# A change to a kernel

A Trainium2 kernel in raw Bass. Each change is traced through the code before it is run; then its result is given, and at the end why.

## The inputs

From the reference program:

~~~python
kernel_name = 'mk_adaln_ffn_d1_seqx_r4_a46738'
_drawn_inputs = setup_inputs
def setup_inputs(seed: int=0):
    np.random.seed(seed)
    _w = jnp.asarray
    def _rec_inputs():
        import jax
        import jax.numpy as jnp
        _rk = jax.random.key(seed)
        x = -7.109e-05 + 0.9999 * jax.random.normal(jax.random.fold_in(_rk, 1), (32, 64, 512), jnp.float32)
        _lenS = 64 - jax.random.randint(jax.random.fold_in(_rk, 7), (32,), 0, max(1, 64 // 4) + 1, jnp.int32)
        _lenS2 = 64 - jax.random.randint(jax.random.fold_in(_rk, 8), (32,), 0, max(1, 64 // 4) + 1, jnp.int32)
        itok_B_1_198 = jax.random.randint(jax.random.fold_in(_rk, 11), (32,), 1, 199, jnp.int32)
        return (x, itok_B_1_198)
    x, itok_B_1_198 = _rec_inputs()
    def _L0_cond_setup():
        import jax, jax.numpy as jnp
        import numpy as np
        B, C, T = (128, 64, 512)
        S, D = (200, 64)
        key = jax.random.key(seed)
        k1, k2, k3 = jax.random.split(key, 3)
        x = jax.random.normal(k1, (B, C, T), dtype=jnp.float32)
        conditions = jax.random.randint(k2, (B,), 0, S, dtype=jnp.int64)
        weights = jax.random.normal(k3, (S, C, D), dtype=jnp.float32) / jnp.sqrt(jnp.float32(C))
        return {'x': x, 'conditions': conditions, 'weights': weights}
    _L0_cond_all = _L0_cond_setup()
    _L0_cond_in = {k: v for k, v in _L0_cond_all.items() if k in ('weights',)}
    del _L0_cond_all
    def _L0_ffn_setup():
        import jax, jax.numpy as jnp
        import numpy as np
        B, S, D = (4, 512, 512)
        E, F, K = (8, 256, 2)
        SF = 256
        EPS = 1e-06
        def _rmsnorm(x, w, eps=EPS):
            var = jnp.mean(x * x, axis=-1, keepdims=True)
            return x * jax.lax.rsqrt(var + eps) * w
        key = jax.random.key(seed)
        ks = jax.random.split(key, 9)
        g = lambda k, shape, scale: jax.random.normal(k, shape, jnp.float32) * scale
        return {'x': g(ks[0], (B, S, D), 1.0), 'rms_weight': jnp.ones((D,), jnp.float32), 'router_w': g(ks[1], (D, E), 0.02), 'w_gate': g(ks[2], (E, D, F), 0.02), 'w_up': g(ks[3], (E, D, F), 0.02), 'w_down': g(ks[4], (E, F, D), 0.02), 'sw_gate': g(ks[5], (D, SF), 0.02), 'sw_up': g(ks[6], (D, SF), 0.02), 'sw_down': g(ks[7], (SF, D), 0.02)}
    _L0_ffn_all = _L0_ffn_setup()
    _L0_ffn_in = {k: v for k, v in _L0_ffn_all.items() if k in ('rms_weight', 'router_w', 'w_gate', 'w_up', 'w_down', 'sw_gate', 'sw_up', 'sw_down')}
    del _L0_ffn_all
    return {'x': x, 'itok_B_1_198': itok_B_1_198, 'L0_cond_weights': _L0_cond_in['weights'], 'L0_ffn_rms_weight': _L0_ffn_in['rms_weight'], 'L0_ffn_router_w': _L0_ffn_in['router_w'], 'L0_ffn_w_gate': _L0_ffn_in['w_gate'], 'L0_ffn_w_up': _L0_ffn_in['w_up'], 'L0_ffn_w_down': _L0_ffn_in['w_down'], 'L0_ffn_sw_gate': _L0_ffn_in['sw_gate'], 'L0_ffn_sw_up': _L0_ffn_in['sw_up'], 'L0_ffn_sw_down': _L0_ffn_in['sw_down']}
def setup_inputs(seed=0):
    import zlib
    import numpy as np
    out = dict(_drawn_inputs(seed))
    spreads = {'L0_ffn_rms_weight': (1.0, 0.6)}
    factors = {}
    for name, (base, spread) in spreads.items():
        noise = np.random.default_rng([zlib.crc32(name.encode()), seed]).standard_normal(out[name].shape)
        drawn = base * np.exp(spread * noise) if base else spread * noise
        out[name] = jnp.asarray(drawn.astype(out[name].dtype))
    for name, factor in factors.items():
        out[name] = (out[name] * factor).astype(out[name].dtype)
    return out
~~~

## The kernel

This version passes the check below. Parts that the changes do not touch are left out, as marked.

~~~python
from contextlib import ExitStack
import concourse.bass as bass
from concourse import mybir
from concourse.bass import IndirectOffsetOnAxis
ALU = mybir.AluOpType
ACT = mybir.ActivationFunctionType
F32 = mybir.dt.float32
F16 = mybir.dt.float16
I32 = mybir.dt.int32
U32 = mybir.dt.uint32
AX = mybir.AxisListType
P = 128
EPS = 1e-6
H_SHIFT = 11
W_SHIFT = 14
A_SHIFT = 14
EXPONENT = 0x7F800000
RSQRT_SEED = 0x5F3759DF
TINY = 1e-30
HUGE = 1e36
PARTS = ((0, 0), (0, 1), (1, 0))
def adaln_moe_kernel(nc, x, cond, cond_w, rms_w, router_w, w_gate, w_up, w_down, s_gate, s_up, s_down, out):
    B, C, D = x.shape
    S = cond_w.shape[0]
    E, F = w_gate.shape[0], w_gate.shape[2]
    TOP = 2
    NE = E + 1
    NT = B * C // P
    PB = P // C
    ST = 3
    NP = NT // 2
    DC, FC = D // P, F // P
    GU, DN = DC * 2 * F, FC * D
    WE = GU + DN
    NR = TOP * NT + E - 1
    SA = NT // 2
    R0, R1 = SA, SA + NR
    N = NT + NR
    UNROLLED = R0 + 2
    COMBINE_LAG = 4
# ... lines 41 to 44 left out
    h_rows = nc.dram_tensor("h_rows", (NT * P, D), F32).ap()
    odd_T = nc.dram_tensor("odd_T", (NP * P, 2 * D), F16).ap()
    y_routed = nc.dram_tensor("y_routed", (NR * P, D), F32).ap()
    base = nc.dram_tensor("base", (NP * P, D), F32).ap()
    with ExitStack() as ctx:
        def sb(name, shape, dt=F32):
            return ctx.enter_context(nc.sbuf_tensor(name, shape, dt))
        def psum(name):
            return ctx.enter_context(nc.psum_tensor(name, [P, D], F32))
        def sem(name):
            return ctx.enter_context(nc.semaphore(name))
        W_all = sb("W", [P, NE * 2 * WE + NP // 2 * D * 2], F16)
        W = W_all[:, 0:NE * 2 * WE].rearrange("p (e l w) -> p e l w", e=NE, l=2)
# ... lines 58 to 60 left out
        y_mine = Wf[:, WE:WE + TOP * NT * D].rearrange("p (n k d) -> p n k d", n=NT, k=TOP)
        y_last = Wf[:, WE + TOP * NT * D:WE + (TOP * NT + NP) * D].rearrange("p (j d) -> p j d", d=D)
# ... lines 63 to 65 left out
        sums_early = stage[:, 0:2, :].rearrange("p s w -> p (s w)").rearrange("p (j k d) -> p j k d", k=2, d=D)
        sums_late = h[:, :, :].rearrange("p (j k) d -> p j k d", k=2)
        JE = 2 * WE // (2 * D)
        oddT = sb("oddT", [P, 2, D], F16)
        rows = sb("rows", [P, 2, D])
        rowsT = sb("rowsT", [P, 2, 2, D], F16)
# ... lines 72 to 114 left out
        top = sb("top", [P, TOP, NT])
        tsum = sb("tsum", [P, NT])
        sel = sb("sel", [P, NT, E], F16)
        before = sb("before", [P, P], F16)
# ... lines 119 to 140 left out
        is_e = sb("is_e", [P, NR, E])
        by_e = down_scaled[:, 0:2 * NR * E].rearrange("p (m t e) -> p m t e", m=2, t=NR)
        step_unscale = sb("step_unscale", [P, 2, N])
        amax = sb("amax", [P, 2])
        q = sb("q", [P, N])
        r = sb("r", [P, N])
        y_scale = sb("y_scale", [P, N])
        pG = [psum("pG0"), psum("pG1")]
        pY = [psum("pY0"), psum("pY1")]
        pH = [psum("pH0"), psum("pH1")]
        pT = [psum("pT0"), psum("pT1")]
        pC = [pG[1], pY[1], pT[0], pT[1]]
        pLogits = pH[0][:, 0:2 * E]
        pRank = pY[1][:, 0:NT * E]
        pCount = pY[1][:, NT * E:NT * E + E]
        pRows = pY[1][:, 0:NR]
        small_loaded = sem("small_loaded")
        x_loaded = [sem(f"x_loaded{g}") for g in range(3)]
# ... lines 159 to 182 left out
        wscale_ready = sem("wscale_ready")
        gu_hi_ready = sem("gu_hi_ready")
        dn_hi_ready = sem("dn_hi_ready")
        gu_lo_ready = sem("gu_lo_ready")
        dn_scaled = sem("dn_scaled")
        dn_lo_ready = sem("dn_lo_ready")
        exp_in = sem("exp_in")
        exp_out = sem("exp_out")
        sel_ready = sem("sel_ready")
        rank_ready = sem("rank_ready")
        rank_taken = sem("rank_taken")
        places_ready = sem("places_ready")
        steps_marked = sem("steps_marked")
        step_hots_ready = sem("step_hots_ready")
        row_hots_ready = sem("row_hots_ready")
        inverse_ready = sem("inverse_ready")
        rows_table = sem("rows_table")
        step_tables = sem("step_tables")
        rows_loaded = [sem("rows_loaded0"), sem("rows_loaded1")]
        gathered = [sem("gathered0"), sem("gathered1")]
        rowsT_ready = sem("rowsT_ready")
        rhi_ready = sem("rhi_ready")
        rlo_ready = sem("rlo_ready")
        gu_ready = sem("gu_ready")
        silu_ready = sem("silu_ready")
        a_ready = sem("a_ready")
        row_scales = sem("row_scales")
        as_ready = sem("as_ready")
        aT_ready = sem("aT_ready")
        ahi_ready = sem("ahi_ready")
        alo_ready = sem("alo_ready")
        down_ready = sem("down_ready")
        y_ready = sem("y_ready")
        y_stored = [sem("y_stored0"), sem("y_stored1")]
        sums_loaded = sem("sums_loaded")
        y_gathered = [sem(f"y_gathered{n}") for n in range(NT)]
        c_part = sem("c_part")
        c_done = sem("c_done")
        out_written = sem("out_written")
        block = ctx.enter_context(nc.Block())
        def stored(eng, t):
            eng.wait_ge(y_stored[t % 2], 16 * (t // 2 + 1))
        def tile_of(n):
            return n + 1 - 2 * (n % 2)
        def over_rows(ap, width):
            return ap.rearrange("p (m o) -> p m o", o=1).to_broadcast([P, ap.shape[-1], width])
        def over_choices(ap, width):
            return ap.rearrange("p (o s) -> p o s", o=1).to_broadcast([P, TOP * NT, width])
        def gu_chunk(part, c):
            return part.rearrange("p (m c f) -> p c m f", m=2, c=DC)[:, c]
        @block.sync
        def _(sp):
            sp.dma_start(cond_i[:, :], cond.rearrange("(a b) -> a b", a=1).to_broadcast([P, B])).then_inc(small_loaded, 16)
            sp.dma_start(rms[:, :], rms_w.rearrange("(p c) -> p c", c=DC)).then_inc(small_loaded, 16)
            sp.dma_start(router_raw[:, :, :], router_w.rearrange("(p c) e -> p c e", c=DC)).then_inc(small_loaded, 16)
            x_pairs = x_rows.rearrange("(j k p) t -> p j k t", k=2, p=P)
            out_pairs = out_rows.rearrange("(j k p) t -> p j k t", k=2, p=P)
            base_tiles = base.rearrange("(j p) t -> p j t", p=P)
            def load_x(g, lo, hi):
                sp.dma_start(x_even[:, lo:hi, :], x_pairs[:, lo:hi, 0, :]).then_inc(x_loaded[g], 16)
                sp.dma_start(x_odd[:, lo:hi, :], x_pairs[:, lo:hi, 1, :]).then_inc(x_loaded[g], 16)
            def load_expert(n, gate, up, down):
                s = n % ST
                sp.dma_start(stage[:, s, 0:DC * F], gate.rearrange("(p c) f -> p (c f)", c=DC)).then_inc(stage_loaded[s], 16)
                sp.dma_start(stage[:, s, DC * F:GU], up.rearrange("(p c) f -> p (c f)", c=DC)).then_inc(stage_loaded[s], 16)
                sp.dma_start(stage[:, s, GU:WE], down.rearrange("(p c) d -> p (c d)", c=FC)).then_inc(stage_loaded[s], 16)
# ... lines 249 to 255 left out
            def store_h(b, m, f):
                s = 2 * (m % 2)
                sp.wait_ge(h_ready, 2 * b + 2)
                if f:
                    sp.wait_ge(h_stored, 16 * b)
                sp.dma_start(h_rows[bass.ds(b * 2 * P, 2 * P), :].rearrange("(i p) t -> p i t", p=P),
                             h[:, s:s + 2, :]).then_inc(h_stored, 16)
            def next_weights(b):
                sp.wait_ge(gu_lo_ready, b + 1)
                sp.wait_ge(dn_lo_ready, b + 1)
                e = b + ST - 1
                load_expert(b + ST, w_gate[e], w_up[e], w_down[e])
            def store_y(t, k):
                sp.wait_ge(y_ready, t + 1)
                dst = base[t * P:(t + 1) * P, :] if isinstance(t, int) and t < R0 else y_routed[bass.ds((t - R0) * P, P), :]
                sp.dma_start(dst, y[:, k, :]).then_inc(y_stored[k], 16)
            for b in range(NP):
                store_h(b, b % 2, b)
                if b >= 3:
                    store_y(b - 3, (b - 3) % 2)
                sp.wait_ge(odd_lo_ready, b + 1)
                sp.dma_start(odd_T[b * P:(b + 1) * P, :], oddT[:, :, :].rearrange("p l d -> p (l d)")).then_inc(odd_stored, 16)
                if b + ST < NE:
                    next_weights(b)
            for t in range(NP - 3, NP):
                store_y(t, t % 2)
            def load_rows(t):
                sp.wait_ge(gu_ready, t - 1)
                sp.dma_start(rowsT[:, t % 2, :, :].rearrange("p l d -> p (l d)"),
                             odd_T[(t - R1) * P:(t - R1 + 1) * P, :]).then_inc(rows_loaded[t % 2], 16)
            sp.wait_ge(gu_lo_ready, NE)
            sp.wait_ge(dn_lo_ready, NE)
            sp.wait_ge(inverse_ready, 1)
            stored(sp, NP - 2)
            stored(sp, NP - 1)
            with sp.Fori(0, JE) as j:
                store_y(2 * j + R0, 0)
                sp.dma_start(sums_early[:, bass.ds(j, 1), 0, :], x_pairs[:, bass.ds(j, 1), 1, :]).then_inc(sums_loaded, 16)
                store_y(2 * j + (R0 + 1), 1)
                sp.dma_start(sums_early[:, bass.ds(j, 1), 1, :], base_tiles[:, bass.ds(j, 1), :]).then_inc(sums_loaded, 16)
            for j in range(JE, NP):
                store_y(2 * j + R0, 0)
                sp.dma_start(sums_late[:, j - JE, 0, :], x_pairs[:, j, 1, :]).then_inc(sums_loaded, 16)
                store_y(2 * j + R0 + 1, 1)
                sp.dma_start(sums_late[:, j - JE, 1, :], base_tiles[:, j, :]).then_inc(sums_loaded, 16)
            with sp.Fori(R0 // 2 + NP, (R1 - 5) // 2) as g:
                for k in range(2):
                    store_y(2 * g + k, k)
            sp.wait_ge(odd_stored, 16 * NP)
            for t in range(R1 - 5, N - 3):
                if t < R1:
                    store_y(t, t % 2)
                if t + 3 >= R1:
                    load_rows(t + 3)
            def store_out(n):
                sp.wait_ge(c_done, n + 1)
                j, k = n // 2, n % 2
                src = sums_early[:, j, k, :] if j < JE else sums_late[:, j - JE, k, :]
                sp.dma_start(out_pairs[:, j, 1 - k, :], src).then_inc(out_written, 16)
            for n in range(NT):
                store_out(n)
            sp.wait_ge(out_written, 16 * NT)
        @block.gpsimd
        def _(pool):
            g_ = nc.gpsimd
            small = dict(allow_small_or_imprecise_dtypes=True)
            g_.memset(ident[:, :], 0.0).then_inc(pool_done, 1)
            g_.memset(before[:, :], 1.0).then_inc(pool_done, 1)
            g_.memset(bd[:, :, :], 0.0).then_inc(pool_done, 1)
            for b in range(PB):
                pool.wait_ge(pool_done, 3 + b)
                g_.iota(row_in_c[b * C:(b + 1) * C, :], [[0, 1]], base=0, channel_multiplier=1, **small).then_inc(pool_done, 1)
            pool.wait_ge(small_loaded, 48)
            pool.wait_ge(pool_done, 3 + PB)
            g_.tensor_scalar(cond_f[:, :], cond_i[:, :], 0.0, S - 1.0, ALU.max, ALU.min).then_inc(pool_done, 1)
            pool.wait_ge(pool_done, 4 + PB)
            for b in range(PB):
                if b:
                    pool.wait_ge(idx_ready, b)
                part = slice(b * C, (b + 1) * C)
                mine = cond_f[part, :].rearrange("p (i b) -> p b i", b=PB)[:, b, :]
                g_.tensor_scalar(cond_idx[part, :], mine, float(C), row_in_c[part, 0:1],
                                 ALU.mult, ALU.add).then_inc(idx_ready, 1)
            pool.wait_ge(idx_ready, PB)
            def gather_cond(g):
                for i in range(2 * g, 2 * g + 2):
                    g_.indirect_dma_start(out=cw[:, i, :], out_offset=None, in_=cond_rows,
                                          in_offset=IndirectOffsetOnAxis(ap=cond_idx[:, i:i + 1], axis=0)
                                          ).then_inc(cw_loaded[g], 16)
# ... lines 345 to 350 left out
            def reduce_max(n, k):
                pool.wait_ge(wmax_ready, n + 1)
                pool.wait_ge(dmax_ready, n + 1)
                g_.partition_all_reduce(gmx[:, k, :], mx[:, k, :], P, bass.bass_isa.ReduceOp.max).then_inc(wgmax_ready, 1)
            def down_low(n, k, f):
                e = n
                pool.wait_ge(wscale_ready, n + 1)
                g_.tensor_scalar(down_scaled[:, :], stage[:, n % ST, GU:WE], scl[:, k, 1:2], None, ALU.mult).then_inc(dn_scaled, 1)
                pool.wait_ge(dn_hi_ready, n + 1)
                pool.wait_ge(dn_scaled, n + 1)
                g_.tensor_tensor(W[:, e, 1, GU:WE], down_scaled[:, :], W[:, e, 0, GU:WE], ALU.subtract).then_inc(dn_lo_ready, 1)
            pool.wait_ge(small_reduced, 1)
            g_.partition_all_reduce(small_gmax[:, :], small_max[:, :], P, bass.bass_isa.ReduceOp.max).then_inc(small_ready, 1)
            reduce_max(0, 0)
            g_.affine_select(out=before[:, :], in_=before[:, :], compare_op=ALU.is_gt, fill=0.0,
                             base=0, pattern=[[1, P]], channel_multiplier=-1).then_inc(const_ready, 1)
            g_.memset(ones[:, :], 1.0).then_inc(const_ready, 1)
            g_.iota(iota_row[:, :], [[1, P]], base=0, channel_multiplier=0, **small).then_inc(const_ready, 1)
            g_.iota(iota_step[:, :], [[1, NR]], base=0, channel_multiplier=0, **small).then_inc(const_ready, 1)
            g_.iota(iota_tile[:, :], [[1, NR]], base=0, channel_multiplier=0, **small).then_inc(const_ready, 1)
            g_.iota(iota_e[:, :], [[1, E]], base=0, channel_multiplier=0, **small).then_inc(const_ready, 1)
            g_.iota(token[:, :], [[P, NT]], base=0, channel_multiplier=1, **small).then_inc(const_ready, 1)
# ... lines 373 to 381 left out
            for k in range(TOP):
                mine = one_hot_step[:, k * NT:(k + 1) * NT, :]
                g_.tensor_tensor(mine, mine, over_rows(token[:, :], NR), ALU.mult).then_inc(step_hots_ready, 1)
            pool.wait_ge(rows_table, 1)
            pool.wait_ge(h_stored, 16 * NP)
            for t in range(R0, R1):
                if t >= R0 + 2:
                    pool.wait_ge(rowsT_ready, t - R0 - 1)
                g_.indirect_dma_start(out=rows[:, t % 2, :], out_offset=None, in_=h_rows,
                                      in_offset=IndirectOffsetOnAxis(ap=step_rows[:, t:t + 1], axis=0)
                                      ).then_inc(gathered[t % 2], 16)
            pool.wait_ge(down_ready, R1)
            for t in (R1 - 2, R1 - 1):
                stored(pool, t)
# ... lines 396 to 402 left out
        def _(dve):
            v = nc.vector
            links = [0]
            def link(ins):
                links[0] += 1
                ins.then_inc(dve_step, 1)
                dve.wait_ge(dve_step, links[0])
# ... lines 410 to 416 left out
            def split_router():
                dve.wait_ge(small_ready, 1)
                link(v.tensor_scalar(router_pw2[:, :], small_gmax[:, 1:2], TINY, HUGE, ALU.max, ALU.min))
                link(v.tensor_scalar(router_pw2[:, :].bitcast(U32), router_pw2[:, :].bitcast(U32), EXPONENT, None, ALU.bitwise_and))
                v.tensor_scalar(router_unscale[:, :], router_pw2[:, :], float(2.0 ** -(W_SHIFT + H_SHIFT)), None, ALU.mult)
                link(v.reciprocal(router_scl[:, :], router_pw2[:, :]))
                link(v.tensor_scalar(router_scl[:, :], router_scl[:, :], float(2 ** W_SHIFT), None, ALU.mult))
                link(v.tensor_scalar(router16[:, 0], router[:, :, :], router_scl[:, 0:1], None, ALU.mult))
                v.scalar_tensor_tensor(router16[:, 1], router[:, :, :], router_scl[:, 0:1], router16[:, 0],
                                       ALU.mult, ALU.subtract).then_inc(router_ready, 1)
            def weight_scale(n, k, e):
                dve.wait_ge(wgmax_ready, n + 1)
                v.tensor_scalar(mxc[:, 1:2], gmx[:, k, 1:2], TINY, HUGE, ALU.max, ALU.min)
                link(v.tensor_scalar(mxc[:, 0:1], gmx[:, k, 0:1], small_gmax[:, 0:1], TINY, ALU.mult, ALU.max))
                link(v.tensor_scalar(mxc[:, 0:1], mxc[:, 0:1], HUGE, None, ALU.min))
                link(v.tensor_scalar(pw2[:, :].bitcast(U32), mxc[:, :].bitcast(U32), EXPONENT, None, ALU.bitwise_and))
                v.tensor_scalar(unscale[:, 0, bass.ds(e, 1)], pw2[:, 0:1], float(2.0 ** -(W_SHIFT + H_SHIFT)), None, ALU.mult)
                v.tensor_scalar(unscale[:, 1, bass.ds(e, 1)], pw2[:, 1:2], float(2.0 ** -W_SHIFT), None, ALU.mult)
                link(v.reciprocal(inv2[:, :], pw2[:, :]))
                link(v.tensor_scalar(scl[:, k, :], inv2[:, :], float(2 ** W_SHIFT), None, ALU.mult))
                v.tensor_scalar(row_scl[:, k, :], rms[:, :], scl[:, k, 0:1], None, ALU.mult).then_inc(wscale_ready, 1)
            def down_max(n, k):
                dve.wait_ge(stage_loaded[n % ST], 48 * (n // ST + 1))
                if n >= 2:
                    dve.wait_ge(wgmax_ready, n - 1)
                v.tensor_reduce(mx[:, k, 1:2], stage[:, n % ST, GU:WE], AX.X, ALU.max, apply_absolute_value=True).then_inc(dmax_ready, 1)
            def gate_up_low(n, k, e, b=None):
                dve.wait_ge(wscale_ready, n + 1)
                for c in range(DC):
                    if b is not None:
                        norm_factors(b, (5 + c,))
                    dve.wait_ge(gu_hi_ready, DC * n + c + 1)
                    ins = v.scalar_tensor_tensor(gu_chunk(W[:, e, 1, 0:GU], c), gu_chunk(stage[:, n % ST, 0:GU], c),
                                                 row_scl[:, k, c:c + 1], gu_chunk(W[:, e, 0, 0:GU], c),
                                                 ALU.mult, ALU.subtract)
                ins.then_inc(gu_lo_ready, 1)
# ... lines 453 to 473 left out
            def odd_low(b):
                dve.wait_ge(odd_hi_ready, b + 1)
                v.tensor_tensor(oddT[:, 1, :], pH[1][:, :], oddT[:, 0, :], ALU.subtract).then_inc(odd_lo_ready, 1)
            def diagonal(i, k):
                for b in range(PB):
                    part = slice(b * C, (b + 1) * C)
                    v.tensor_copy(bd[part, k, b * C:(b + 1) * C], cw[part, i, :]).then_inc(bd_ready, 1)
            def diagonals(b, m):
                for j in range(2):
                    dve.wait_ge(cond_done, 2 * b + j + 1)
                    diagonal(2 * b + 4 + j, 2 * m + j)
            def rows_low(t, k, bank):
                dve.wait_ge(rhi_ready, t + 1)
                v.tensor_tensor(rowsT[:, k, 1, :], pH[bank][:, :], rowsT[:, k, 0, :], ALU.subtract).then_inc(rlo_ready, 1)
            def gated(t, k, f, bank):
                dve.wait_ge(silu_ready, t + 1)
                if f >= 2:
                    dve.wait_ge(as_ready, t - 1)
                one = bass.ds(t, 1)
                v.scalar_tensor_tensor(a[:, k, :], pG[bank][:, F:2 * F], step_unscale[:, 0, one], silu[:, k, :],
                                       ALU.mult, ALU.mult).then_inc(a_ready, 1)
                dve.wait_ge(a_ready, t + 1)
                v.tensor_reduce(amax[:, k:k + 1], a[:, k, :], AX.X, ALU.max, apply_absolute_value=True).then_inc(row_scales, 1)
                dve.wait_ge(row_scales, 4 * t + 1)
                v.tensor_scalar(q[:, one], amax[:, k:k + 1], TINY, float(2.0 ** -A_SHIFT), ALU.max, ALU.mult).then_inc(row_scales, 1)
                dve.wait_ge(row_scales, 4 * t + 2)
                v.reciprocal(r[:, one], q[:, one]).then_inc(row_scales, 1)
                v.tensor_tensor(y_scale[:, one], q[:, one], step_unscale[:, 1, one], ALU.mult).then_inc(row_scales, 1)
            def a_low(t, k, source):
                dve.wait_ge(ahi_ready, t + 1)
                v.tensor_tensor(aT[:, k, 1, :], source[:, 0:F], aT[:, k, 0, :], ALU.subtract).then_inc(alo_ready, 1)
            def take_base(t, k, f):
                dve.wait_ge(down_ready, t + 1)
                dve.wait_ge(row_scales, 4 * t + 4)
                if f >= 2:
                    dve.wait_ge(y_stored[k], 16 * (t // 2) if isinstance(t, int) else 8 * (t - k))
                v.scalar_tensor_tensor(y[:, k, :], pY[0][:, :], y_scale[:, bass.ds(t, 1)], x_even[:, t, :],
                                       ALU.mult, ALU.add).then_inc(y_ready, 1)
            def take_logits(b):
                dve.wait_ge(routed, b + 1)
                v.tensor_scalar(logits[:, bass.ds(2 * b, 2), :], pLogits.rearrange("p (i e) -> p i e", e=E),
                                router_unscale[:, 0:1], None, ALU.mult).then_inc(logits_taken, 1)
            def pair(b, m):
# ... lines 517 to 535 left out
                weight_scale(b + 1, 1 - m, b + 1)
            def step(t, k):
                inside = isinstance(t, int)
                if not inside or t + 1 < R1:
                    rows_low(t + 1, 1 - k, 1 - k)
                if not inside or t < N:
                    gated(t, k, 2, k)
                if not inside or (t > R0 and t <= N):
                    a_low(t - 1, 1 - k, pT[1 - k])
            def wide(ap):
                return ap.rearrange("p (i o) -> p i o", o=1).to_broadcast([P, NT, E])
            def exp_input():
                dve.wait_ge(logits_taken, NP)
                link(v.tensor_reduce(red[:, :], logits[:, :, :], AX.X, ALU.max))
                v.tensor_tensor(logits[:, :, :], logits[:, :, :], wide(red[:, :]), ALU.subtract).then_inc(exp_in, 1)
                for e in range(E):
                    ins = v.memset(prefer[:, :, e], float(E - e))
                dve.wait_ge(const_ready, 9)
                link(ins)
            def choose():
# ... lines 556 to 559 left out
                for k in range(TOP):
# ... lines 561 to 565 left out
                    if k == 0:
                        link(v.scalar_tensor_tensor(probs[:, :, :], chosen[:, k], -2.0, probs[:, :, :], ALU.mult, ALU.add))
                v.tensor_tensor(sel[:, :, :], chosen[:, 0], chosen[:, 1], ALU.add).then_inc(sel_ready, 1)
                link(v.tensor_tensor(tsum[:, :], top[:, 0, :], top[:, 1, :], ALU.add))
                link(v.reciprocal(tsum[:, :], tsum[:, :]))
                for k in range(TOP):
                    link(v.tensor_tensor(top[:, k, :], top[:, k, :], tsum[:, :], ALU.mult))
            def place():
                dve.wait_ge(rank_ready, 1)
                link(v.tensor_scalar(tiles_i[:, 0, :], pCount, float(P - 1), None, ALU.add))
                link(v.tensor_scalar(tiles_i[:, 1, :], tiles_i[:, 0, :], P.bit_length() - 1, None, ALU.logical_shift_right))
                link(v.tensor_copy(tiles_f[:, :], tiles_i[:, 1, :]))
                link(v.tensor_tensor(tiles_below[:, :, :], is_below[:, :, :],
                                     tiles_f[:, :].rearrange("p (o e) -> p o e", o=1).to_broadcast([P, E, E]), ALU.mult))
                link(v.tensor_reduce(start[:, :], tiles_below[:, :, :], AX.X, ALU.add))
                link(v.tensor_scalar(start_row[:, :], start[:, :], float(P), None, ALU.mult))
                by_tile = start_row[:, :].rearrange("p (o e) -> p o e", o=1).to_broadcast([P, NT, E])
                v.tensor_tensor(slot_e[:, :, :], pRank.rearrange("p (i e) -> p i e", e=E), by_tile, ALU.add).then_inc(rank_taken, 1)
                dve.wait_ge(rank_taken, 1)
                each = slot_e[:, :, :].rearrange("p (o i) e -> p o (i e)", o=1).to_broadcast([P, TOP, NT * E])
                flat_picks = picks[:, :, :, :].rearrange("p k i e -> p k (i e)")
                link(v.tensor_tensor(flat_picks, chosen[:, :, :, :].rearrange("p k i e -> p k (i e)"), each, ALU.mult))
                link(v.tensor_reduce(slot_f[:, :, :].rearrange("p k i -> p (k i)"),
                                     picks[:, :, :, :].rearrange("p k i e -> p (k i) e"), AX.X, ALU.add))
                link(v.tensor_copy(slot_i[:, :, :], slot_f[:, :, :]))
                flat = slot_i[:, :, :].rearrange("p k i -> p (k i)")
# ... lines 592 to 595 left out
                dve.wait_ge(h_stored, 16 * NP)
                v.tensor_tensor(one_hot_step[:, :, :], over_choices(iota_step[:, :], NR), over_rows(split_f[:, 1, :], NR),
                                ALU.is_equal).then_inc(steps_marked, 1)
                v.tensor_tensor(one_hot_row[:, :, :], over_choices(iota_row[:, :], P), over_rows(split_f[:, 0, :], P),
                                ALU.is_equal).then_inc(row_hots_ready, 1)
            def routed_rows():
                dve.wait_ge(inverse_ready, 1)
                v.tensor_copy(step_rows[:, R0:R1], pRows).then_inc(rows_table, 1)
            def tables():
                steps_over = iota_tile[:, :].rearrange("p (t o) -> p t o", o=1)
                started = is_e[:, :, 0:E - 1]
                link(v.tensor_tensor(started, steps_over.to_broadcast([P, NR, E - 1]),
                                     start[:, 1:E].rearrange("p (o e) -> p o e", o=1).to_broadcast([P, NR, E - 1]), ALU.is_ge))
                link(v.tensor_reduce(expert_f[:, :], started, AX.X, ALU.add))
                v.tensor_scalar(expert[:, R0:R1], expert_f[:, :], 1.0, None, ALU.add)
                link(v.tensor_tensor(is_e[:, :, :], expert_f[:, :].rearrange("p (t o) -> p t o", o=1).to_broadcast([P, NR, E]),
                                     iota_e[:, :].rearrange("p (o e) -> p o e", o=1).to_broadcast([P, NR, E]), ALU.is_equal))
                dve.wait_ge(dn_lo_ready, NE)
                for m in range(2):
                    ins = v.tensor_tensor(by_e[:, m], is_e[:, :, :],
                                          unscale[:, m, 1:NE].rearrange("p (o e) -> p o e", o=1).to_broadcast([P, NR, E]), ALU.mult)
                link(ins)
                v.tensor_reduce(step_unscale[:, :, R0:R1], by_e[:, :, :, :], AX.X, ALU.add).then_inc(step_tables, 1)
            def shared_unscale():
                for m in range(2):
                    for lo, hi in ((0, R0), (R1, N)):
                        ins = v.tensor_scalar(step_unscale[:, m, lo:hi], amax[:, 0:1].to_broadcast([P, hi - lo]), 0.0,
                                              unscale[:, m, 0:1], ALU.mult, ALU.add)
                link(ins)
                v.memset(amax[:, :], 0.0).then_inc(step_tables, 1)
            def combine(n):
                i, j, k = tile_of(n), n // 2, n % 2
                o = sums_early[:, j, k, :] if j < JE else sums_late[:, j - JE, k, :]
                dve.wait_ge(sums_loaded, 16 * NT)
                if n >= 1:
                    dve.wait_ge(c_done, n)
                if k == 0:
                    dve.wait_ge(y_ready, R1 + j + 1)
                    v.tensor_tensor(o, o, y_last[:, j, :], ALU.add).then_inc(c_part, 1)
                    dve.wait_ge(c_part, 3 * j + 1)
                dve.wait_ge(y_gathered[n], 32)
                v.scalar_tensor_tensor(o, y_mine[:, n, 0, :], top[:, 0, i:i + 1], o, ALU.mult, ALU.add).then_inc(c_part, 1)
                dve.wait_ge(c_part, 3 * j + 2 + k)
                v.scalar_tensor_tensor(o, y_mine[:, n, 1, :], top[:, 1, i:i + 1], o, ALU.mult, ALU.add).then_inc(c_done, 1)
            dve.wait_ge(pool_done, 3 + PB)
            link(v.memset(amax[:, :], 0.0))
            for i in range(4):
                if i % 2 == 0:
                    dve.wait_ge(cw_loaded[i // 2], 32)
                diagonal(i, i)
            norm_factors(0)
            down_max(0, 0)
            split_router()
            weight_scale(0, 0, 0)
            dve.wait_ge(const_ready, 9)
            link(v.tensor_tensor(is_below[:, :, :], iota_e[:, :].rearrange("p (e o) -> p e o", o=1).to_broadcast([P, E, E]),
                                 iota_e[:, :].rearrange("p (o e) -> p o e", o=1).to_broadcast([P, E, E]), ALU.is_gt))
            shared_unscale()
            for b in range(NP):
                pair(b, b % 2)
            exp_input()
            take_base(R0 - 3, 1, 2)
            choose()
            a_low(R0 - 2, 0, pY[0])
            place()
            gated(R0 - 1, 1, 2, 0)
            take_base(R0 - 2, 0, 2)
            routed_rows()
            a_low(R0 - 1, 1, pY[0])
            gate_up_low(NE - 1, 0, NE - 1)
            tables()
            take_base(R0 - 1, 1, 2)
            rows_low(R0, 0, 0)
            step(R0, 0)
            step(R0 + 1, 1)
            with dve.Fori(0, (R1 - 1 - UNROLLED) // 2) as g:
                for j in range(2):
                    step(2 * g + (UNROLLED + j), j)
            n = 0
            for t in range(R1 - 1, N + 1):
                step(t, t % 2)
                if t >= R1 + COMBINE_LAG:
                    for _ in range(2):
                        combine(n)
                        n += 1
            while n < NT:
                combine(n)
                n += 1
        @block.scalar
        def _(act):
            sc = nc.scalar
            def square(i, k):
                act.wait_ge(cond_done, i + 1)
                if not isinstance(i, int) or i > 0:
                    act.wait_ge(ss_ready, i)
                sc.activation(junk[:, :], pC[k][:, :], ACT.Square, accum_out=ss[:, bass.ds(i, 1)]).then_inc(ss_ready, 1)
            def normalise(b, j, m, f):
                i, k = 2 * b + j, 2 * m + j
                act.wait_ge(norm_step, 12 * (b + 1))
                if f >= 2:
                    act.wait_ge(hT_ready, i - 3)
                    act.wait_ge(h_stored, 16 * (b - 1))
                sc.activation(h[:, k, :], pC[k][:, :], ACT.Copy, scale=rstd[:, bass.ds(i, 1)]).then_inc(h_ready, 1)
            def weight_sums(n, k):
                act.wait_ge(stage_loaded[n % ST], 48 * (n // ST + 1))
                sc.activation(W[:, n, 0, 0:GU], stage[:, n % ST, 0:GU], ACT.Abs, accum_out=mx[:, k, 0:1]).then_inc(wmax_ready, 1)
            def high(n, k):
                act.wait_ge(wscale_ready, n + 1)
                for c in range(DC):
                    sc.activation(gu_chunk(W[:, n, 0, 0:GU], c), gu_chunk(stage[:, n % ST, 0:GU], c), ACT.Copy,
                                  scale=row_scl[:, k, c:c + 1]).then_inc(gu_hi_ready, 1)
                sc.activation(W[:, n, 0, GU:WE], stage[:, n % ST, GU:WE], ACT.Copy, scale=scl[:, k, 1:2]).then_inc(dn_hi_ready, 1)
            def rows_high(t, k, f, bank):
                if f >= 2:
                    act.wait_ge(gu_ready, t - 1)
                sc.activation(rowsT[:, k, 0, :], pH[bank][:, :], ACT.Copy).then_inc(rhi_ready, 1)
            def odd_high(b):
                act.wait_ge(hT_ready, 2 * b + 2)
                if b >= 1:
                    act.wait_ge(routed, b)
                    act.wait_ge(odd_stored, 16 * b)
                sc.activation(oddT[:, 0, :], pH[1][:, :], ACT.Copy).then_inc(odd_hi_ready, 1)
            def silu_gate(t, k, f, bank):
                act.wait_ge(gu_ready, t + 1)
                if f >= 2:
                    act.wait_ge(a_ready, t - 1)
                sc.activation(silu[:, k, :], pG[bank][:, 0:F], ACT.Silu, scale=step_unscale[:, 0, bass.ds(t, 1)]).then_inc(silu_ready, 1)
            def scale_rows(t, k, f):
                act.wait_ge(row_scales, 4 * t + 3)
                if f >= 2:
                    act.wait_ge(aT_ready, t - 1)
                sc.activation(a_scaled[:, k, :], a[:, k, :], ACT.Copy, scale=r[:, bass.ds(t, 1)]).then_inc(as_ready, 1)
            def a_high(t, k, f, source):
                act.wait_ge(aT_ready, t + 1)
                if f >= 2:
                    act.wait_ge(down_ready, t - 1)
                sc.activation(aT[:, k, 0, :], source[:, 0:F], ACT.Copy).then_inc(ahi_ready, 1)
            def take_y(t, k):
                act.wait_ge(down_ready, t + 1)
                act.wait_ge(row_scales, 4 * t + 4)
                last = isinstance(t, int) and t >= R1
                if not last:
                    act.wait_ge(y_stored[k], 16 * (t // 2) if isinstance(t, int) else 8 * (t - k))
                dst = y_last[:, t - R1, :] if last else y[:, k, :]
                sc.activation(dst, pY[k][:, :], ACT.Copy, scale=y_scale[:, bass.ds(t, 1)]).then_inc(y_ready, 1)
            def pair(b, m):
# ... lines 742 to 771 left out
            a_high(R0 - 1, 1, 2, pY[0])
            def step(t, k):
                inside = isinstance(t, int)
                if not inside or t + 1 < R1:
                    act.wait_ge(rowsT_ready, t + 2 - R0)
                    rows_high(t + 1, 1 - k, 2, 1 - k)
                if not inside or t < N:
                    silu_gate(t, k, 2, k)
                if not inside or t >= R0 + 2:
                    take_y(t - 2, k)
                if not inside or t < N:
                    scale_rows(t, k, 2)
                if not inside or (t > R0 and t <= N):
                    a_high(t - 1, 1 - k, 2, pT[1 - k])
            act.wait_ge(rowsT_ready, 1)
            rows_high(R0, 0, 2, 0)
            act.wait_ge(step_tables, 2)
            step(R0, 0)
            step(R0 + 1, 1)
            with act.Fori(0, (R1 - 1 - UNROLLED) // 2) as g:
                for j in range(2):
                    step(2 * g + (UNROLLED + j), j)
            for t in range(R1 - 1, N + 2):
                step(t, t % 2)
        @block.tensor
        def _(pe):
            t_ = nc.tensor
            pe.wait_ge(const_ready, 1)
            def condition(i, k, xt, f):
                pe.wait_ge(bd_ready, PB * (i + 1))
                if f:
                    pe.wait_ge(h_ready, i - 3)
                t_.matmul(pC[k][:, :], bd[:, k, :], xt, start=True, stop=True).then_inc(cond_done, 1)
            def transpose_h(b, j, m, f):
                pe.wait_ge(h_ready, 2 * b + j + 1)
                if f and j == 0:
                    pe.wait_ge(logits_taken, b)
                if f and j == 1:
                    pe.wait_ge(odd_lo_ready, b)
                chunks = h[:, 2 * m + j, :].rearrange("p (d c) -> p c d", c=DC)
                for c in range(DC):
                    ins = t_.transpose(pH[j][:, c * P:(c + 1) * P], chunks[:, c, :], ident[:, :])
                ins.then_inc(hT_ready, 1)
            def route(b, m):
                pe.wait_ge(rlo_ready, b + 1)
                pe.wait_ge(odd_lo_ready, b + 1)
                for j, rowT in enumerate((rowsT[:, m], oddT)):
                    for c in range(DC):
                        for n, (u, w) in enumerate(PARTS):
                            ins = t_.matmul(pLogits[:, j * E:(j + 1) * E], rowT[:, u, c * P:(c + 1) * P], router16[:, w, c, :],
                                            start=(c == 0 and n == 0), stop=(c == DC - 1 and n == 2))
                ins.then_inc(routed, 1)
            def transpose_rows(t, k):
                pe.wait_ge(gathered[k], 8 * (t - k - R0) + 16)
                pe.wait_ge(rlo_ready, t - 1)
                chunks = rows[:, k, :].rearrange("p (d c) -> p c d", c=DC)
                for c in range(DC):
                    ins = t_.transpose(pH[k][:, c * P:(c + 1) * P], chunks[:, c, :], ident[:, :])
                ins.then_inc(rowsT_ready, 1)
            def step_expert(t):
                if isinstance(t, int) and (t < R0 or t >= R1):
                    return 0
                if isinstance(t, int) and t == R0:
                    pe.wait_ge(step_tables, 2)
                return pe.value_load(expert[0:1, bass.ds(t, 1)], min_val=0, max_val=E)
            def gate_up(t, k, e, bank, taken):
                if isinstance(t, int) and t >= R1:
                    pe.wait_ge(rows_loaded[k], 16 * ((t - R1) // 2 + 1))
                else:
                    pe.wait_ge(rlo_ready, t + 1)
                if taken is not None:
                    pe.wait_ge(a_ready, taken)
                for c in range(DC):
                    for m, (u, w) in enumerate(PARTS):
                        ins = t_.matmul(pG[bank][:, :].rearrange("p (m f) -> p m f", m=2), rowsT[:, k, u, c * P:(c + 1) * P],
                                        gu_chunk(W[:, e, w, 0:GU], c),
                                        start=(c == 0 and m == 0), stop=(c == DC - 1 and m == 2))
                ins.then_inc(gu_ready, 1)
            def transpose_a(t, k, bank, free):
                pe.wait_ge(as_ready, t + 1)
                if free is not None:
                    pe.wait_ge(*free)
                chunks = a_scaled[:, k, :].rearrange("p (f c) -> p c f", c=FC)
                for c in range(FC):
                    ins = t_.transpose(bank[:, c * P:(c + 1) * P], chunks[:, c, :], ident[:, :])
                ins.then_inc(aT_ready, 1)
            def down(t, k, e, bank, taken):
                pe.wait_ge(alo_ready, t + 1)
                if taken is not None:
                    pe.wait_ge(y_ready, taken)
                for c in range(FC):
                    for m, (u, w) in enumerate(PARTS):
                        ins = t_.matmul(bank[:, :], aT[:, k, u, c * P:(c + 1) * P], W[:, e, w, GU + c * D:GU + (c + 1) * D],
                                        start=(c == 0 and m == 0), stop=(c == FC - 1 and m == 2))
                ins.then_inc(down_ready, 1)
            def pair(b, m):
                for j in range(2):
                    transpose_h(b, j, m, b)
                if b + 2 < NP:
                    if b % 2 == 0 and b < 4:
                        pe.wait_ge(x_loaded[b // 2 + 1], 32)
                    condition(2 * b + 4, 2 * m, x_even[:, b + 2, :], 1)
# ... lines 874 to 876 left out
                if b >= 1:
                    gate_up(b - 1, 1 - m, 0, 0, b - 1 if b >= 2 else None)
                if b >= 2:
                    transpose_a(b - 2, m, pY[0], (y_ready, b - 2) if b >= 3 else None)
                if b == 0:
                    pe.wait_ge(router_ready, 1)
# ... lines 883 to 893 left out
            def ranks():
                pe.wait_ge(sel_ready, 1)
                pe.wait_ge(const_ready, 9)
                flat = sel[:, :, :].rearrange("p i e -> p (i e)")
                t_.matmul(pRank, before[:, :], flat, start=True, stop=False)
                for n in range(1, NT):
                    t_.matmul(pRank[:, n * E:], ones[:, :], flat[:, 0:(NT - n) * E], start=False, stop=(n == NT - 1))
                for n in range(NT):
                    ins = t_.matmul(pCount, ones[:, :], sel[:, n, :], start=(n == 0), stop=(n == NT - 1))
                ins.then_inc(rank_ready, 1)
            def invert():
                pe.wait_ge(row_hots_ready, 1)
                pe.wait_ge(step_hots_ready, TOP)
                pe.wait_ge(rank_taken, 1)
                for m in range(TOP * NT):
                    ins = t_.matmul(pRows, one_hot_row[:, m, :], one_hot_step[:, m, :], start=(m == 0), stop=(m == TOP * NT - 1))
                ins.then_inc(inverse_ready, 1)
# ... lines 911 to 916 left out
            down(R0 - 1, 1, 0, pY[0], None)
            def step(t, k):
                inside = isinstance(t, int)
                if not inside or t + 1 < R1:
                    transpose_rows(t + 1, 1 - k)
                if not inside or t < N:
                    gate_up(t, k, step_expert(t), k, t if inside and t == R0 else t - 1)
                if not inside or t >= R0 + 2:
                    if inside and t == R0 + 3:
                        pe.wait_ge(rows_table, 1)
                    down(t - 2, k, step_expert(t - 2), pY[k], t - 2 if inside and t == R0 + 2 else t - 3)
                if not inside or (t > R0 and t <= N):
                    transpose_a(t - 1, 1 - k, pT[1 - k], (alo_ready, t - 2))
# ... lines 930 to 940 left out
_INS = ['x', 'itok_B_1_198', 'L0_cond_weights', 'L0_ffn_rms_weight', 'L0_ffn_router_w', 'L0_ffn_w_gate', 'L0_ffn_w_up',
        'L0_ffn_w_down', 'L0_ffn_sw_gate', 'L0_ffn_sw_up', 'L0_ffn_sw_down']
def kernel(**inputs):
# ... lines 944 to 949 left out
    for name in _INS:
        a = _np.ascontiguousarray(inputs[name])
        arrays[f"in_{name}_dram"] = a
        args.append(nc.dram_tensor(f"in_{name}_dram", a.shape, _mybir.dt.from_np(a.dtype), kind="ExternalInput").ap())
    shape = inputs['x'].shape
    args.append(nc.dram_tensor("out_dram", tuple(shape), _mybir.dt.float32, kind="ExternalOutput").ap())
# ... lines 956 to 959 left out
~~~

## The check

Each version is built for the chip and then run in the instruction-level simulator with its race detector on. The run must end, and the outputs must be finite and agree with the reference within bounds. A version can fail by a data race, a semaphore race, a deadlock, NaN or inf, wrong values, a read of memory that it has not written, or a refusal by the build. The simulator fills memory that was never written with NaN and refuses most reads of bytes that still belong to an earlier tile.

## Change 1, to the kernel above

~~~diff
--- before.py
+++ after.py
@@ -216,14 +216,20 @@
         y_stored = [sem("y_stored0"), sem("y_stored1")]
         sums_loaded = sem("sums_loaded")
         y_gathered = [sem(f"y_gathered{n}") for n in range(NT)]
-        c_part = sem("c_part")
-        c_done = sem("c_done")
+        summed = sem("summed")
         out_written = sem("out_written")
         block = ctx.enter_context(nc.Block())
         def stored(eng, t):
             eng.wait_ge(y_stored[t % 2], 16 * (t // 2 + 1))
         def tile_of(n):
             return n + 1 - 2 * (n % 2)
+        def last_T(t):
+            j = t - R1
+            if j % 4 < 2:
+                return rows[:, j % 4, :].bitcast(F16).rearrange("p (l d) -> p l d", l=2)
+            return rowsT[:, j % 2, :, :]
+        def sum_of(j, k):
+            return sums_early[:, j, k, :] if j < JE else sums_late[:, j - JE, k, :]
         def over_rows(ap, width):
             return ap.rearrange("p (m o) -> p m o", o=1).to_broadcast([P, ap.shape[-1], width])
         def over_choices(ap, width):
@@ -280,9 +286,12 @@
             for t in range(NP - 3, NP):
                 store_y(t, t % 2)
             def load_rows(t):
-                sp.wait_ge(gu_ready, t - 1)
-                sp.dma_start(rowsT[:, t % 2, :, :].rearrange("p l d -> p (l d)"),
-                             odd_T[(t - R1) * P:(t - R1 + 1) * P, :]).then_inc(rows_loaded[t % 2], 16)
+                j = t - R1
+                if j < 2:
+                    sp.wait_ge(rowsT_ready, NR)
+                else:
+                    sp.wait_ge(gu_ready, R1 + max(0, j - 3))
+                sp.dma_start(last_T(t), odd_T[j * P:(j + 1) * P, :].rearrange("p (l d) -> p l d", l=2)).then_inc(rows_loaded[j % 2], 16)
             sp.wait_ge(gu_lo_ready, NE)
             sp.wait_ge(dn_lo_ready, NE)
             sp.wait_ge(inverse_ready, 1)
@@ -302,18 +311,21 @@
                 for k in range(2):
                     store_y(2 * g + k, k)
             sp.wait_ge(odd_stored, 16 * NP)
-            for t in range(R1 - 5, N - 3):
-                if t < R1:
-                    store_y(t, t % 2)
-                if t + 3 >= R1:
-                    load_rows(t + 3)
-            def store_out(n):
-                sp.wait_ge(c_done, n + 1)
-                j, k = n // 2, n % 2
-                src = sums_early[:, j, k, :] if j < JE else sums_late[:, j - JE, k, :]
-                sp.dma_start(out_pairs[:, j, 1 - k, :], src).then_inc(out_written, 16)
-            for n in range(NT):
-                store_out(n)
+            store_y(R1 - 5, (R1 - 5) % 2)
+            load_rows(R1)
+            load_rows(R1 + 1)
+            store_y(R1 - 4, (R1 - 4) % 2)
+            store_y(R1 - 3, (R1 - 3) % 2)
+            load_rows(R1 + 2)
+            load_rows(R1 + 3)
+            store_y(R1 - 2, (R1 - 2) % 2)
+            store_y(R1 - 1, (R1 - 1) % 2)
+            for t in range(R1 + 4, N):
+                load_rows(t)
+            for j in range(NP):
+                for k in (1, 0):
+                    sp.wait_ge(summed, 5 * j + 5 - k)
+                    sp.dma_start(out_pairs[:, j, 1 - k, :], sum_of(j, k)).then_inc(out_written, 16)
             sp.wait_ge(out_written, 16 * NT)
         @block.gpsimd
         def _(pool):
@@ -623,20 +635,21 @@
                                               unscale[:, m, 0:1], ALU.mult, ALU.add)
                 link(ins)
                 v.memset(amax[:, :], 0.0).then_inc(step_tables, 1)
-            def combine(n):
-                i, j, k = tile_of(n), n // 2, n % 2
-                o = sums_early[:, j, k, :] if j < JE else sums_late[:, j - JE, k, :]
-                dve.wait_ge(sums_loaded, 16 * NT)
-                if n >= 1:
-                    dve.wait_ge(c_done, n)
-                if k == 0:
+            def combine(j, part):
+                k, what = ((0, -1), (1, 0), (0, 0), (1, 1), (0, 1))[part]
+                o = sum_of(j, k)
+                if j == 0 and part == 0:
+                    dve.wait_ge(sums_loaded, 16 * NT)
+                if part >= 2:
+                    dve.wait_ge(summed, 5 * j + part - 1)
+                if what < 0:
                     dve.wait_ge(y_ready, R1 + j + 1)
-                    v.tensor_tensor(o, o, y_last[:, j, :], ALU.add).then_inc(c_part, 1)
-                    dve.wait_ge(c_part, 3 * j + 1)
+                    v.tensor_tensor(o, o, y_last[:, j, :], ALU.add).then_inc(summed, 1)
+                    return
+                n = 2 * j + k
                 dve.wait_ge(y_gathered[n], 32)
-                v.scalar_tensor_tensor(o, y_mine[:, n, 0, :], top[:, 0, i:i + 1], o, ALU.mult, ALU.add).then_inc(c_part, 1)
-                dve.wait_ge(c_part, 3 * j + 2 + k)
-                v.scalar_tensor_tensor(o, y_mine[:, n, 1, :], top[:, 1, i:i + 1], o, ALU.mult, ALU.add).then_inc(c_done, 1)
+                i = tile_of(n)
+                v.scalar_tensor_tensor(o, y_mine[:, n, what, :], top[:, what, i:i + 1], o, ALU.mult, ALU.add).then_inc(summed, 1)
             dve.wait_ge(pool_done, 3 + PB)
             link(v.memset(amax[:, :], 0.0))
             for i in range(4):
@@ -671,16 +684,19 @@
             with dve.Fori(0, (R1 - 1 - UNROLLED) // 2) as g:
                 for j in range(2):
                     step(2 * g + (UNROLLED + j), j)
-            n = 0
             for t in range(R1 - 1, N + 1):
-                step(t, t % 2)
-                if t >= R1 + COMBINE_LAG:
-                    for _ in range(2):
-                        combine(n)
-                        n += 1
-            while n < NT:
-                combine(n)
-                n += 1
+                j = t - R1 - COMBINE_LAG
+                if t < N:
+                    gated(t, t % 2, 2, t % 2)
+                if j >= 0:
+                    combine(j, 0)
+                a_low(t - 1, (t - 1) % 2, pT[(t - 1) % 2])
+                if j >= 0:
+                    for part in range(1, 5):
+                        combine(j, part)
+            for j in range(N + 1 - R1 - COMBINE_LAG, NP):
+                for part in range(5):
+                    combine(j, part)
         @block.scalar
         def _(act):
             sc = nc.scalar
@@ -836,14 +852,15 @@
                 return pe.value_load(expert[0:1, bass.ds(t, 1)], min_val=0, max_val=E)
             def gate_up(t, k, e, bank, taken):
                 if isinstance(t, int) and t >= R1:
-                    pe.wait_ge(rows_loaded[k], 16 * ((t - R1) // 2 + 1))
+                    pe.wait_ge(rows_loaded[(t - R1) % 2], 16 * ((t - R1) // 2 + 1))
                 else:
                     pe.wait_ge(rlo_ready, t + 1)
                 if taken is not None:
                     pe.wait_ge(a_ready, taken)
+                rowT = last_T(t) if isinstance(t, int) and t >= R1 else rowsT[:, k]
                 for c in range(DC):
                     for m, (u, w) in enumerate(PARTS):
-                        ins = t_.matmul(pG[bank][:, :].rearrange("p (m f) -> p m f", m=2), rowsT[:, k, u, c * P:(c + 1) * P],
+                        ins = t_.matmul(pG[bank][:, :].rearrange("p (m f) -> p m f", m=2), rowT[:, u, c * P:(c + 1) * P],
                                         gu_chunk(W[:, e, w, 0:GU], c),
                                         start=(c == 0 and m == 0), stop=(c == DC - 1 and m == 2))
                 ins.then_inc(gu_ready, 1)
~~~

### Trace

1. Hunks in order.
   - Semaphores: `c_part` and `c_done` become one `summed`. `last_T(t)` names four row slots, `rows[:, 0..1]` viewed as F16 and `rowsT[:, 0..1]`. `sum_of` names the output slots.
   - `load_rows`: new waits (`rowsT_ready`, `gu_ready`), new destination, semaphore `rows_loaded[j % 2]`.
   - SP tail: `store_y` for R1-5..R1-1 interleaved with `load_rows`; output stores wait on `summed`.
   - `combine(j, part)`: five parts per pair.
   - DVE tail: `gated`, part 0, `a_low`, parts 1..4.
   - PE `gate_up`: waits on `rows_loaded[(t - R1) % 2]` and reads `last_T(t)`.

2. Constants from x = (32, 64, 512): P=128, NT=16, NP=8, E=8, NE=9, DC=4, F=256, GU=2048, WE=3072, NR=39, R0=8, R1=47, N=55, JE=6144/1024=6. R1 is odd, so k=t%2 is 1 for j=0, while the new index is j%2=0.

3. Operands. `rows` is [P, 2, 512] F32. One slot bitcast to F16 is 1024 elements, rearranged to [2, 512], equal to `rowsT[:, s]`. `odd_T` rows are 2*D = 1024 F16, so the DMA does not cast. The matmul stationary slice `rowT[:, u, c*P:(c+1)*P]` is [128, 128] F16 in SBUF, as before. `odd_T` is complete by `sp.wait_ge(odd_stored, 16 * NP)`. These operands are legal.

4. Slot map: j=0 rows[0], 1 rows[1], 2 rowsT[0], 3 rowsT[1], 4 rows[0], 5 rows[1], 6 rowsT[0], 7 rowsT[1].
   Can the DMA for j=0 overwrite a gathered row still needed? Last gathers: t=45 into rows[1], t=46 into rows[0]. `transpose_rows` waits on `gathered[k]` and increments `rowsT_ready` once for t=8..46, 39 in all. `sp.wait_ge(rowsT_ready, NR)` therefore follows both gathers and both reads. Closed.

5. j=2 and j=3 write rowsT. Last compute uses are gate_up(45) on slot 1 and gate_up(46) on slot 0. `gu_ready` reaches 47 after gate_up(46), and the wait is R1+max(0,-1)=47, and R1+0=47 for j=3. Their writers `rows_high` and `rows_low` precede through `rlo_ready`. Closed.
   j=4 waits 48 (t=47, j=0 read), j=5 waits 49, j=6 waits 50 (t=49, j=2 read), j=7 waits 51. Each slot is read before it is overwritten.

6. Could SP block the pipeline at `rowsT_ready` 39? It comes after store_y(42). The 39th transpose is in PE step(45), after down(42) (y_ready 41), gate_up(44) (a_ready 43) and transpose_a(43). take_y(41) needs only the store of 39. Nothing there needs store_y(43), so SP proceeds.
   store_y(44) needs take_y(44), hence down(44) in PE step(46), which needs no loaded odd row. store_y(45) needs PE step(47), whose gate_up(47) needs j=0, already issued. store_y(46) needs PE step(48), which needs j=1, already issued. gate_up(49) and (50) use j=2 and 3, issued before store_y(45). gate_up(51) needs j=4, issued after store_y(46). No cycle.

7. Now the counts on `rows_loaded`. j=0, 2, 4, 6 increment `rows_loaded[0]`; gate_up(47) waits `>= 16`, gate_up(49) `>= 32`, gate_up(51) `>= 48`, gate_up(53) `>= 64`. Is each DMA on a semaphore landed before the next on it is issued?
   The old load waited `gu_ready, t - 1`: for t=49 that is 48, so gate_up(47) had finished, and gate_up(47) had waited for the load of 47. That was the ordering.
   New j=2 waits `gu_ready` 47, which only says gate_up(46) finished. gate_up(46) takes the `rlo_ready` branch and never touches `rows_loaded`.

8. Do other waits between close it? SP between j=0 and j=2: `store_y(43)` waits y_ready 44 and `store_y(44)` waits y_ready 45. y_ready 45 comes from take_y(44), after down(44) in PE step(46). gate_up(47), the first reader of `rows_loaded[0]`, is in step(47), later on PE. DVE and ACT do not wait on `rows_loaded`. SP itself has no wait on it. Nothing orders the landing of j=0 before the issue of j=2.

9. Being on one SP queue does not help. The Trainium skill's page "DMA: Bandwidth & Descriptors" says completion is not FIFO per issuing engine, and that with two in-flight DMAs on one semaphore a wait for the first's count can be filled by early engine completions of the second. So `wait_ge(rows_loaded[0], 16)` in gate_up(47) can be met by a mixture of increments of j=0 and j=2.

10. The same for j=1 and j=3: j=1 is issued right after j=0, j=3 waits only `gu_ready` 47, and both add to `rows_loaded[1]`. gate_up(48) waits 16 there.
    j=4: its `gu_ready` 48 proves j=0 landed, but j=2 is first waited for by gate_up(49). `store_y(46)` needs down(46) in step(48), before gate_up(49). So j=2 and j=4 overlap as well. The pattern repeats for j=3/5, 4/6 and 5/7.

11. For contrast, the other streams: `store_h` has `sp.wait_ge(h_stored, 16 * b)` before its next store; `y_stored[k]` is waited by the writer of y before slot k is stored again; `sums_loaded` and `out_written` are awaited only at their full 16*NT. The new loads have no equivalent.

12. `summed`: part 0 makes 5j+1 on k=0; part 1 makes 5j+2 on k=1; part 2 waits 5j+1, part 3 waits 5j+2, part 4 waits 5j+3. Each read-modify-write waits for the previous one on its slot. The store of k=1 waits 5j+4 (after part 3) and of k=0 waits 5j+5. All increments are DVE's, in its strict FIFO. Closed.

13. DVE tail: t=46 runs gated(46), a_low(45); t=51 runs gated(51), combine(0,0) with y_ready 48 from ACT step(49), a_low(50), parts 1..4; t=55 skips gated, runs combine(4,0) and a_low(54). Then j=5..7. `rows_low` is dropped for no t below R1-1. part 1 at t=51 waits for `y_gathered[1]`, which depends on store_y(46), already reached in step 6. The first `sums_loaded` wait dominates later combines. No fault.

14. Weighing: data slots, operands, sums and progress hold. The one fault is the pairs of unordered loads sharing `rows_loaded[0]` and `rows_loaded[1]`, with an intermediate-count wait at gate_up(47). It stands in the dependency structure whatever the timing, and a race detector should name it as a semaphore race. A data race on the partly landed row would be its consequence, and values in a FIFO-timed run would likely be right. The forecast is a semaphore race; the remaining chance of a pass is that the detector treats one queue's DMAs as completing in order.

Verdict before the run: it fails with a semaphore race (chance of passing: 14 in 100).

### Result

The version failed with a semaphore race.

~~~text
SemaphoreRace: SP (I-273) increments semaphore 155:rows_loaded0 from 16 to 32 and is not ordered after PE (I-3588)'s wait for it >= 16, which can be met by SP (I-265) (incremented it to 16) and also by this update: on hardware the wait may pass after either.
~~~

## Trying a fix

Steps 7 to 10 found this. I-3588 is `gate_up(47)`'s wait for 16 on `rows_loaded0`; I-265 is the load for j=0, and I-273, raising 16 to 32, is j=2's. Each of the four slots needs its own semaphore; later loads are already held back.

~~~diff
--- before.py
+++ after.py
@@ -199,5 +199,5 @@
         rows_table = sem("rows_table")
         step_tables = sem("step_tables")
-        rows_loaded = [sem("rows_loaded0"), sem("rows_loaded1")]
+        rows_loaded = [sem(f"rows_loaded{s}") for s in range(4)]
         gathered = [sem("gathered0"), sem("gathered1")]
         rowsT_ready = sem("rowsT_ready")
@@ -292,5 +292,5 @@
                 else:
                     sp.wait_ge(gu_ready, R1 + max(0, j - 3))
-                sp.dma_start(last_T(t), odd_T[j * P:(j + 1) * P, :].rearrange("p (l d) -> p l d", l=2)).then_inc(rows_loaded[j % 2], 16)
+                sp.dma_start(last_T(t), odd_T[j * P:(j + 1) * P, :].rearrange("p (l d) -> p l d", l=2)).then_inc(rows_loaded[j % 4], 16)
             sp.wait_ge(gu_lo_ready, NE)
             sp.wait_ge(dn_lo_ready, NE)
@@ -853,5 +853,5 @@
             def gate_up(t, k, e, bank, taken):
                 if isinstance(t, int) and t >= R1:
-                    pe.wait_ge(rows_loaded[(t - R1) % 2], 16 * ((t - R1) // 2 + 1))
+                    pe.wait_ge(rows_loaded[(t - R1) % 4], 16 * ((t - R1) // 4 + 1))
                 else:
                     pe.wait_ge(rlo_ready, t + 1)
~~~

Loads j and j+4 share a semaphore. For j=4 to 7 the `gu_ready` waits of 48 to 51 follow `gate_up(47)` to `gate_up(50)`, whose waits for 16 they therefore follow too; the second waits are for 32. No wait is added, so progress is unchanged. Two more semaphores are needed, and counting on from 155 stays well under 256. Left-out lines that use `rows_loaded`, or a hidden fault in the sums, remain the risk. Chance of passing: 90 in 100.

The patched version passed the check.

The pass confirms separate semaphores as a cure for the reported race; the patched version was not run on a chip. Nothing of the look-ahead is given up: the waits before the loads stand, and only two semaphores are added. The three edits are one change. The other pairs of step 10 are mended by the same lines, though no run reported them singly. Separate semaphores are not the only cure: holding each load until `gate_up` has passed its wait for the previous load on that semaphore, as before the change, would also order them, but would give up part of the look-ahead.

## Why change 1 failed

A wait for less than the whole count on a semaphore that two DMAs in flight share can be filled by either or by a mixture of both; the message and the Trainium skill's "DMA: Bandwidth & Descriptors" give the rule. Before the change `sp.wait_ge(gu_ready, t - 1)` gave 48 for t=49, so `gate_up(47)` had passed its wait. On a chip, `gate_up(47)` could then read a row that has not fully landed; this kernel was not run on one.

The trace in hindsight. The forecast was right, by the real cause. Steps 7 and 8 decided it: `gu_ready` 47 covers only `gate_up(46)`, and the stores between j=0 and j=2 reach only `down(44)` in PE step(46). The result settles step 14's doubt whether the detector would take one queue's DMAs as completing in order: it does not. The further pairs in step 10 (1/3, 2/4, 3/5, 4/6, 5/7) follow by the same reasoning, each with its own counts. Step 13's `y_gathered` dependence rests partly on left-out gather lines; the pass fits it.

To carry over. When a change lets DMAs that share a semaphore run further ahead, look at each wait for less than their whole count. Every increment that it does not count must be ordered after that wait, or after the increments that it does count; otherwise give the DMAs in flight separate semaphores.
